# A change to a kernel

A Trainium2 kernel in raw Bass. Each change is traced through the code before it is run; then its result is given, and at the end why.

## The inputs

The reference program's inputs, by name, type and shape:

~~~text
x: float32 [3125, 256]
src: int32 [50000]
dst: int32 [50000]
edge_type_6: int32 [50000]
edge_type_64: int32 [50000]
node_type_3: int32 [3125]
L0_gnn_query_emb: float32 [256]
L0_gnn_Wq: float32 [256, 256]
L0_gnn_bq: float32 [256]
L0_gnn_Wk: float32 [256, 256]
L0_gnn_bk: float32 [256]
L0_gnn_Wv: float32 [256, 256]
L0_gnn_bv: float32 [256]
L0_gnn_rel_w: float32 [64, 64]
L0_gnn_Wo: float32 [256, 256]
L0_gnn_bo: float32 [256]
L0_gnn_gamma: float32 [256]
L0_gnn_beta: float32 [256]
L1_gnn_Wk: float32 [3, 256, 256]
L1_gnn_bk: float32 [3, 256]
L1_gnn_Wq: float32 [3, 256, 256]
L1_gnn_bq: float32 [3, 256]
L1_gnn_Wv: float32 [3, 256, 256]
L1_gnn_bv: float32 [3, 256]
L1_gnn_Wa: float32 [3, 256, 256]
L1_gnn_ba: float32 [3, 256]
L1_gnn_rel_pri: float32 [6, 4]
L1_gnn_rel_att: float32 [6, 4, 64, 64]
L1_gnn_rel_msg: float32 [6, 4, 64, 64]
L1_gnn_skip: float32 [3]
L1_gnn_ln_g: float32 [3, 256]
L1_gnn_ln_b: float32 [3, 256]
~~~

## The kernel

This version passes the check below. Parts that the changes do not touch are left out, as marked.

~~~python
import concourse.bass as bass
from concourse import mybir
from contextlib import ExitStack
FP = mybir.dt.float32
BF = mybir.dt.bfloat16
I32 = mybir.dt.int32
ALU = mybir.AluOpType
ACT = mybir.ActivationFunctionType
AX = mybir.AxisListType
N = 3125
E = 50000
D = 256
H = 4
DK = D // H
# ... lines 15 to 20 stand in the diff
NROW = -(-E // EW)
STEPS = NROW + NT - 1
Q = STEPS // 2
SLOTS = 2 * EW
U = 4
ITERS = STEPS // U
RING = 10
HOTS = 5
RING_BIT = 13
LAG = 2
C = H * NR
ACCW = D + NR
# ... lines 33 to 38 left out
class Tally:
    def __init__(self, eng, sem):
        self.eng, self.sem, self.n, self.at = eng, sem, 0, 0
    def done(self, ins):
        self.n += 1
        ins.then_inc(self.sem, 1)
        self.eng.wait_ge(self.sem, self.at + self.n)
    def turn(self, i, each):
        self.at, self.n = i * each, 0
def sbuf(ctx, nc, name, shape, dt):
    return ctx.enter_context(nc.sbuf_tensor(name, shape, dt))
def semaphores(ctx, nc, prefix):
    made = []
    def sem(name):
        made.append(nc.alloc_semaphore(prefix + name))
        return made[-1]
# ... lines 55 to 59 left out
class Persistent:
    def __init__(self, ctx, nc):
        self.ident = sbuf(ctx, nc, "ident_wide", [128, 132], FP)
        self.part = sbuf(ctx, nc, "part", [128, 1], FP)
# ... lines 64 to 86 left out
        self.Qs = sbuf(ctx, nc, "Qs", [128, NT, 3, D], BF)
# ... lines 88 to 96 left out
        self.S = sbuf(ctx, nc, f"S{layer}", [128, STEPS, 2, H], FP)
        self.W = sbuf(ctx, nc, f"W{layer}", [128, STEPS, 2, H], FP)
    def eye(self, n):
        return self.ident[0:n, 1:1 + n]
NU = 5
NIT = NT // NU
def back(u):
    return {0: 1, 1: 3}.get(u, 2)
def flat(ap):
    return ap.rearrange("p a b -> p (a b)")
def tile(t2d, t, width):
    return t2d[:, bass.ds(t * width, width)]
def loop(eng, count, body):
    body(0, True)
    with eng.Fori(1, count) as i:
        body(i, False)
def turns(eng, body):
    body(0, True, False)
    with eng.Fori(1, NIT - 1) as i:
        body(i, False, False)
    body(NIT - 1, False, True)
def row_bc(vec, n):
    return vec.rearrange("(a d) -> a d", a=1).partition_broadcast(n)
def order_phase(nc, g, src, dst, et6, et64):
    with ExitStack() as ctx:
        sb = lambda name, shape, dt: sbuf(ctx, nc, "r_" + name, shape, dt)
        sem = semaphores(ctx, nc, "r_")
        W2 = 400
        PE_ = E // W2
        QF = NROW // 2
# ... lines 127 to 133 left out
        after = sb("after", [PE_, W2], I32)
# ... lines 135 to 150 left out
        row = sb("row", [QF, SLOTS], FP)
# ... lines 152 to 169 left out
        waited = sem("waited")
        dve_own = sem("dve_own")
# ... lines 172 to 238 left out
        def _(dve):
# ... lines 240 to 251 left out
            with dve.If(sort > 0):
# ... lines 253 to 261 left out
                def turn(c, first):
# ... lines 263 to 290 left out
def setup_phase(nc, g, x):
    with ExitStack() as ctx:
        sb = lambda name, shape, dt: sbuf(ctx, nc, name, shape, dt)
        ps = lambda name, shape: ctx.enter_context(nc.psum_tensor(name, shape, FP))
        sem = semaphores(ctx, nc, "e_")
        lasti = sb("lasti", [1, NROW], I32)
        last = sb("last", [1, NROW], FP)
# ... lines 298 to 321 left out
        psA = ps("psA", [128, 512])
        psB = ps("psB", [128, 512])
        psC = ps("psC", [128, 512])
        psT = [ps(f"psT{n}", [128, 512]) for n in range(4)]
# ... lines 326 to 343 left out
        dve_own = sem("dve_own")
# ... lines 345 to 381 left out
        def _(pe):
# ... lines 383 to 394 left out
            for n, rows in enumerate((EF[:, 1], EF[:, 0], dloc, EF[:, 3])):
                rows = rows[:, :, :]
# ... lines 397 to 482 left out
def project_phase(nc, g, query, Wq, bq, Wk, bk, Wv, bv):
    with ExitStack() as ctx:
        sb = lambda name, shape, dt: sbuf(ctx, nc, name, shape, dt)
        sem = semaphores(ctx, nc, "")
        Wt = sb("p_W", [128, 2, 3, D], FP)
        bias = sb("p_bias", [P, 3 * D], FP)
        qe = sb("p_qe", [P, D], FP)
        stats = sb("p_stats", [P, NU, 6], FP)
        mv = sb("p_mv", [P, NU, 2], FP)
        std = sb("p_std", [P, NU], FP)
        rstd = sb("p_rstd", [P, NU], FP)
        norm = sb("p_norm", [P, NU, D], FP)
# ... lines 495 to 498 left out
        psT = [ctx.enter_context(nc.psum_tensor(f"p_psT{s}", [128, 512], FP)) for s in range(2)]
        psM = [[ctx.enter_context(nc.psum_tensor(f"p_psM{s}{c}", [128, 512], FP)) for c in range(2)] for s in range(2)]
        w_loaded = sem("p_w_loaded")
        var_ready = sem("p_var_ready")
        std_ready = sem("p_std_ready")
        norm_ready = sem("p_norm_ready")
# ... lines 505 to 515 left out
        waited = sem("p_waited")
        query_ready = sem("p_query_ready")
        dve_own = sem("p_dve_own")
        block = ctx.enter_context(nc.Block())
        HALF = 3 * D // 2
        X2, H2, Q2 = flat(g.X1[:, :, :]), flat(g.Hn[:, :, :]), g.Qs[0:P, :, :, :].rearrange("p t s d -> p (t s d)")
# ... lines 522 to 554 left out
            def turn(i, first, last):
                if not last:
                    moments(i + 1)
                for u in range(NU):
                    if not last:
                        relu(i + 1, u)
                    if u < NU - 1:
                        move(i, u + 1, first)
                    elif not last:
                        move(i + 1, 0, False)
                    split(i, u)
# ... lines 566 to 620 left out
            def turn(i, first, last):
                if not last:
                    moments(i + 1)
                for u in range(NU):
                    if not last:
                        normalise(i + 1, u, False)
                    move(i, u, first)
# ... lines 628 to 640 left out
            def turn_input(i, u, first):
                k = i * NU + u
                pe.wait_ge(enh_ready, k + 1)
                if not first or u >= 2:
                    pe.wait_ge(enhT_ready, k - back(u) + 1)
                for c in range(2):
                    ins = nc.tensor.transpose(psT[u % 2][:, c * P:(c + 1) * P], enh[:, u, c * 128:(c + 1) * 128],
                                              g.eye(P))
                ins.then_inc(enhT_in_psum, 1)
# ... lines 650 to 667 left out
def score_phase(nc, g, layer, table, rel_w):
    L = f"s{layer}_"
    with ExitStack() as ctx:
        sb = lambda name, shape, dt: sbuf(ctx, nc, L + name, shape, dt)
        sem = semaphores(ctx, nc, L)
        parts = 2 if layer == 0 else 1
# ... lines 674 to 677 left out
        hot = sb("hot", [P, U, parts * EW], BF)
# ... lines 679 to 688 left out
        waited = sem("waited")
# ... lines 690 to 698 left out
        dve_own = sem("dve_own")
# ... lines 700 to 756 left out
        def _(pe):
            if layer == 0:
                pe.wait_ge(rel_ready, 1)
            def look_up(i, first):
                for u in range(U):
# ... lines 762 to 766 left out
                    for f in range(2):
                        cols = slice(f * 128, f * 128 + 128)
# ... lines 769 to 814 left out
def softmax_phase(nc, g, layer):
    L = f"m{layer}_"
    rels = NR if layer == 1 else 1
    cols = H * rels
    XS, FS = 4, 2
    with ExitStack() as ctx:
        sb = lambda name, shape, dt: sbuf(ctx, nc, L + name, shape, dt)
        sem = semaphores(ctx, nc, L)
        row = lambda h: slice(h * SLOTS, (h + 1) * SLOTS)
# ... lines 824 to 860 left out
        dve_own = sem("dve_own")
# ... lines 862 to 1019 left out
def aggregate_phase(nc, g, layer):
    L = f"a{layer}_"
    with ExitStack() as ctx:
        sb = lambda name, shape, dt: sbuf(ctx, nc, L + name, shape, dt)
        sem = semaphores(ctx, nc, L)
        width = ACCW if layer == 0 else D
        turns = STEPS // RING
# ... lines 1027 to 1029 left out
        hot = sb("hot", [128, HOTS, 2, P], FP)
        psA = [ctx.enter_context(nc.psum_tensor(f"{L}psA{s}", [128, 512], FP)) for s in range(HOTS)]
# ... lines 1032 to 1067 left out
        def _(act):
# ... lines 1069 to 1074 left out
            def turn(i, first):
                for u in range(RING):
                    k = i * RING + u
                    act.wait_ge(diff_ready, k + 1)
                    if not first or u >= HOTS:
                        act.wait_ge(hot_ready, k - HOTS + 1)
                    nc.scalar.activation(dist[:, u % HOTS, :, :], diff[:, u % HOTS, :, :], ACT.Abs) \
                        .then_inc(dist_ready, 1)
                    if not (first and u == 0):
                        one_hot(k - 1, (u - 1) % HOTS, first and u - 1 < HOTS)
# ... lines 1085 to 1101 left out
        def _(dve):
# ... lines 1103 to 1111 left out
            def add(k, s, base, start):
# ... lines 1113 to 1115 left out
                nc.vector.tensor_tensor(acc2[:, bass.ds(base, width)], acc2[:, bass.ds(base, width)],
                                        psA[s][0:P, 0:width], ALU.add).then_inc(added, 1)
            def turn(i, first):
                at = node_tiles(i)
                for u in range(RING):
                    k = i * RING + u
                    dve.wait_ge(v_loaded[u], 16 * (i + 1))
                    if layer == 0:
                        nc.vector.tensor_tensor(v[:, u, :, D:ACCW], iota[:, :, 0:NR],
                                                ecol[:, bass.ds(k * 2, 2)].unsqueeze(2).to_broadcast([128, 2, NR]),
                                                ALU.is_equal)
                    rows = v[:, u, :, 0:D].rearrange("p f (h e) -> p f h e", h=H)
                    nc.vector.tensor_tensor(rows, rows,
                                            W3[:, bass.ds(k * 2 * H, 2 * H)].rearrange("p (f h) -> p f h", f=2)
                                            .unsqueeze(3).to_broadcast([128, 2, H, DK]),
                                            ALU.mult).then_inc(weighted, 1)
                    if not first or u >= LAG:
                        add(k - LAG, (u - LAG) % HOTS, at[u], first and u == LAG)
            loop(dve, turns, turn)
            at = node_tiles(turns)
            for u in range(LAG):
# ... lines 1137 to 1144 stand in the diff
        sem = semaphores(ctx, nc, "o_")
        Wt = sb("W", [128, 2, D], FP)
        bob, gab, beb = sb("bo", [P, D], FP), sb("gamma", [P, D], FP), sb("beta", [P, D], FP)
        types = g.Qs[:, :, :, :].rearrange("p t s d -> p (t s d)")[:, 0:2 * N].bitcast(I32)
        deg = sb("deg", [P, NT], FP)
        alone = sb("alone", [P, NT], FP)
# ... lines 1151 to 1156 left out
        stats = sb("stats", [P, NU, 6], FP)
        norm = sb("norm", [P, NU, D], FP)
        mv = sb("mv", [P, 2, NU, 2], FP)
        std = sb("std", [P, 2, NU], FP)
        rstd = sb("rstd", [P, 2, NU], FP)
        psT = [ctx.enter_context(nc.psum_tensor(f"o_psT{s}", [128, 512], FP)) for s in range(2)]
        psO = [ctx.enter_context(nc.psum_tensor(f"o_psO{s}", [128, 512], FP)) for s in range(NU)]
        loaded = sem("loaded")
# ... lines 1165 to 1169 left out
        out_in_psum = sem("out_in_psum")
        y_ready = sem("y_ready")
        hb_ready = sem("hb_ready")
        xb_ready = sem("xb_ready")
        stats_ready = [sem(f"stats_ready{n}") for n in range(2)]
        var_ready = [sem(f"var_ready{n}") for n in range(2)]
        std_ready = [sem(f"std_ready{n}") for n in range(2)]
        rstd_ready = [sem(f"rstd_ready{n}") for n in range(2)]
        gained = sem("gained")
        x1_ready = sem("x1_ready")
        norm_ready = sem("norm_ready")
        h_ready = sem("h_ready")
        waited = sem("waited")
        start_own = sem("start_own")
        block = ctx.enter_context(nc.Block())
        X2, H2, A2 = flat(g.X1[:, :, :]), flat(g.Hn[:, :, :]), flat(g.acc[:, :, :])
# ... lines 1186 to 1211 left out
        def _(act):
# ... lines 1213 to 1227 left out
            def turn(i, first, last):
                if not first:
                    deviation(i - 1, 1)
                deviation(i, 0)
                if not first:
                    relu(i - 1)
                if not last:
                    move(i + 1, False)
# ... lines 1236 to 1240 left out
        def _(pe):
            pe.wait_ge(loaded, 64)
            def turn_input(k, u, first):
                pe.wait_ge(msg_ready, k + 1)
                if not first or u >= 2:
                    pe.wait_ge(msgT_ready, k - back(u) + 1)
                for c in range(2):
                    ins = nc.tensor.transpose(psT[u % 2][:, c * P:(c + 1) * P], msg[:, u, c * 128:(c + 1) * 128],
                                              g.eye(P))
                ins.then_inc(msgT_in_psum, 1)
            def turn(i, first):
                turn_input(i * NU, 0, first)
                for u in range(NU):
                    k = i * NU + u
                    if u < NU - 1:
                        turn_input(k + 1, u + 1, first)
                    pe.wait_ge(msgT_ready, k + 1)
                    if not first:
                        pe.wait_ge(y_ready, k - NU + 1)
                    for c in range(2):
                        ins = nc.tensor.matmul(psO[u][0:P, 0:D], msgT[:, u, c, :], Wt[:, c, :],
                                               start=(c == 0), stop=(c == 1))
                    ins.then_inc(out_in_psum, 1)
            loop(pe, NIT, turn)
        @block.vector
        def _(dve):
# ... lines 1267 to 1273 stand in the diff
            dve.wait_ge(loaded, 64)
            def messages(i, first):
                dve.wait_ge(v_loaded, 16 * (i + 1))
                for u in range(NU):
# ... lines 1278 to 1280 left out
                    nc.vector.scalar_tensor_tensor(msg[:, u, :], v0[:, u, :], alone[:, bass.ds(k, 1)],
                                                   A2[:, bass.ds(k * ACCW, D)], ALU.mult, ALU.add).then_inc(msg_ready, 1)
            def moments(i, n, rows, ready):
                dve.wait_ge(ready, i * NU + NU)
                dve.sem_inc(waited, 1)
                for u in range(NU):
                    ins = nc.vector.bn_stats(stats[:, u, :], rows(u))
                ins.then_inc(stats_ready[n], 1)
                dve.wait_ge(stats_ready[n], i + 1)
                dve.sem_inc(waited, 1)
                for u in range(NU):
                    ins = nc.vector.bn_aggr(mv[:, n, u, :], stats[:, u, :])
                ins.then_inc(var_ready[n], 1)
            def invert(i, n):
                dve.wait_ge(std_ready[n], i + 1)
                nc.vector.reciprocal(rstd[:, n, :], std[:, n, :]).then_inc(rstd_ready[n], 1)
                dve.wait_ge(rstd_ready[n], i + 1)
            def normalise(i, first):
                invert(i, 1)
                for u in range(NU):
# ... lines 1301 to 1303 left out
                    nc.vector.tensor_scalar(norm[:, u, :], tile(X2, k, D), mv[:, 1, u, 0:1], rstd[:, 1, u:u + 1],
                                            ALU.subtract, ALU.mult).then_inc(norm_ready, 1)
            def turn(i, number):
                for u in range(NU):
                    k = i * NU + u
                    dve.wait_ge(out_in_psum, k + 1)
                    dve.wait_ge(hb_ready, k + 1)
                    nc.vector.tensor_tensor(y[:, u, :], psO[u][0:P, 0:D], hb[:, u, :], ALU.add).then_inc(y_ready, 1)
                moments(i, 0, lambda u: y[:, u, :], y_ready)
                if number != 0:
                    normalise(i - 1, number == 1)
                if number != NIT - 1:
                    messages(i + 1, False)
                invert(i, 0)
                for u in range(NU):
                    nc.vector.scalar_tensor_tensor(y[:, u, :], y[:, u, :], mv[:, 0, u, 0:1], gab[:, :],
                                                   ALU.subtract, ALU.mult).then_inc(gained, 1)
                for u in range(NU):
                    k = i * NU + u
                    dve.wait_ge(gained, k + 1)
                    dve.wait_ge(xb_ready, k + 1)
                    nc.vector.scalar_tensor_tensor(tile(X2, k, D), y[:, u, :], rstd[:, 0, u:u + 1], xb[:, u, :],
                                                   ALU.mult, ALU.add).then_inc(x1_ready, 1)
                moments(i, 1, lambda u: tile(X2, i * NU + u, D), x1_ready)
            messages(0, True)
            turn(0, 0)
            turn(1, 1)
            with dve.Fori(2, NIT - 1) as i:
                turn(i, None)
            turn(NIT - 1, NIT - 1)
            normalise(NIT - 1, False)
def typed_project_phase(nc, g, ty, Wk, bk, Wq, bq, Wv, bv, rel_att, rel_msg, rel_pri):
    with ExitStack() as ctx:
        sb = lambda name, shape, dt: sbuf(ctx, nc, "t_" + name, shape, dt)
        sem = semaphores(ctx, nc, "t_")
# ... lines 1339 to 1350 stand in the diff
        T = flat(g.acc[:, :, :])[:, 0:2 * NR * 2 * D].rearrange("p (s n) -> p s n", s=2)
        psH = ctx.enter_context(nc.psum_tensor("t_psH", [128, 512], FP))
        psM = [ctx.enter_context(nc.psum_tensor(f"t_psM{c}", [128, 512], FP)) for c in range(2)]
        psK = ctx.enter_context(nc.psum_tensor("t_psK", [128, 512], FP))
# ... lines 1355 to 1360 stand in the diff
        product_ready = sem("product_ready")
        qkv_ready = sem("qkv_ready")
        q1_ready = sem("q1_ready")
        rest_ready = sem("rest_ready")
# ... lines 1365 to 1368 left out
        rel_in_psum = sem("rel_in_psum")
        rel_by_dve = sem("rel_by_dve")
        rel_by_act = sem("rel_by_act")
        stored = [sem(f"stored{u}") for u in range(NU)]
# ... lines 1373 to 1379 stand in the diff
            return psR[m % 4][0:P, 0:NR * DK].rearrange("p (r e) -> p r e", r=NR)
        @block.sync
        def _(sp):
            for n, (W, b) in enumerate(((Wq, bq), (Wk, bk), (Wv, bv))):
# ... lines 1384 to 1390 stand in the diff
                                 rel[:, h, :, :].rearrange("r d e -> d r e")).then_inc(loaded, 16)
            for h in range(H):
                sp.dma_start(pri[(h % 2) * DK:(h % 2 + 1) * DK, h // 2, :],
                             rel_pri[:, h:h + 1].rearrange("r a -> a r").to_broadcast([DK, NR]),
                             allow_slow_non_contiguous=True).then_inc(loaded, 16)
            with sp.Fori(0, NIT) as i:
                for u in range(NU):
# ... lines 1398 to 1400 left out
                    sp.dma_start(table[:, bass.ds(k, 1), :], T[:, u % 2, :].rearrange("p (a n) -> p a n", a=1)) \
                        .then_inc(stored[u], 16)
            for u in range(NU):
                sp.wait_ge(stored[u], 16 * NIT)
        def table_slot_free(eng, i, u, first):
            if u >= 2:
                eng.wait_ge(stored[u - 2], 16 * (i + 1))
            elif not first:
                eng.wait_ge(stored[(u - back(u)) % NU], 16 * i)
        @block.gpsimd
        def _(pool):
            def stage(i, u, first):
                k = i * NU + u
                if not first or u >= 2:
                    pool.wait_ge(product_ready, k - back(u) + 1)
                nc.gpsimd.tensor_copy(types[:, u % 2, :], ty.hot[:, bass.ds(k * P, P)])
                nc.gpsimd.tensor_copy(hs[:, u % 2, :], tile(H2, k, D)).then_inc(hs_ready, 1)
            def body(i, first, last):
                for u in range(NU):
# ... lines 1420 to 1428 left out
                    nc.gpsimd.tensor_tensor(Q2[:, bass.ds(k * 3 * D + 2 * D, D)], rest[:, u % 2, :],
                                            Q2[:, bass.ds(k * 3 * D + D, D)], ALU.subtract).then_inc(q3_ready, 1)
# ... lines 1431 to 1433 left out
        def _(pe):
            pe.wait_ge(loaded, 16 * n_loads)
            pe.wait_ge(scaled, 1)
            def turn_input(i, u, first):
                k = i * NU + u
                if not (first and u == 0):
                    pe.wait_ge(hm_ready, k)
                pe.wait_ge(hs_ready, k + 1)
                for c in range(KC):
                    ins = nc.tensor.transpose(psH[:, c * P:(c + 1) * P], hs[:, u % 2, c * 128:(c + 1) * 128], g.eye(P))
                ins.then_inc(hT_in_psum, 1)
            def relate(k, s, start):
                pe.wait_ge(kvT_ready, k + 1)
                for m in range(2 * H):
# ... lines 1448 to 1451 left out
                    rows = slice((h % 2) * DK, (h % 2 + 1) * DK)
                    col = (m // H) * 2 + h // 2
                    nc.tensor.matmul(psR[m % 4][0:P, 0:NR * DK], kvT[rows, s, col * P:(col + 1) * P],
                                     R[rows, m // H, h // 2, :], start=True, stop=True).then_inc(rel_in_psum, 1)
            def body(i, first, last):
                for u in range(NU):
                    k = i * NU + u
                    pe.wait_ge(hm_ready, k + 1)
                    if not (first and u == 0):
# ... lines 1461 to 1467 stand in the diff
                                ins = nc.tensor.matmul(psM[b][0:P, 0:HALF], hm[:, u % 2, n, c * P:(c + 1) * P],
                                                       Wt[:, c, n, cols], start=False,
                                                       stop=(n == NTY - 1 and c == KC - 1))
                    ins.then_inc(product_ready, 1)
                    if not (first and u == 0):
                        relate(k - 1, 1 if u in (2, 4) else 0, first and u == 1)
                    if u < NU - 1:
                        turn_input(i, u + 1, first)
                    elif not last:
                        turn_input(i + 1, 0, False)
# ... lines 1478 to 1480 left out
                    for c in range(4):
                        ins = nc.tensor.transpose(psK[:, c * P:(c + 1) * P],
                                                  qkv[:, u % 2, D + c * 128:D + (c + 1) * 128], g.eye(P))
                    ins.then_inc(kvT_in_psum, 1)
            turn_input(0, 0, True)
            turns(pe, body)
            relate(NT - 1, 0, False)
        @block.vector
        def _(dve):
            dve.wait_ge(loaded, 16 * n_loads)
            for n in range(H // 2):
# ... lines 1492 to 1497 stand in the diff
                dve.wait_ge(hT_in_psum, k + 1)
                if not first or u >= 2:
                    dve.wait_ge(product_ready, k - back(u) + 1)
                row = ty.row[:, bass.ds(k * P, P)].unsqueeze(1).to_broadcast([128, KC, P])
                for n in range(NTY):
                    ins = nc.vector.scalar_tensor_tensor(hm[:, u % 2, n, :].rearrange("p (c n) -> p c n", c=KC), row,
                                                         float(n), psH[:, 0:KC * P].rearrange("p (c n) -> p c n", c=KC),
                                                         ALU.is_equal, ALU.mult)
                ins.then_inc(hm_ready, 1)
# ... lines 1507 to 1512 left out
            def body(i, first, last):
                for u in range(NU):
# ... lines 1515 to 1524 left out
                    if not first or u >= 2:
                        dve.wait_ge(rel_in_psum, 8 * (k - back(u)) + 8)
# ... lines 1527 to 1531 left out
        def _(act):
            def related(i, u, first):
                k = i * NU + u
                table_slot_free(act, i, u, first)
                for j in range(4):
                    act.wait_ge(rel_in_psum, 8 * k + 2 * j + 2)
                    nc.scalar.copy(rel_out(u % 2, 2 * j + 1), rel_in(2 * j + 1)).then_inc(rel_by_act, 1)
            def body(i, first, last):
                for u in range(NU):
                    k = i * NU + u
                    act.wait_ge(product_ready, k + 1)
                    if not first or u >= 2:
                        act.wait_ge(q3_ready, k - back(u) + 1)
                        act.wait_ge(kvT_in_psum, k - back(u) + 1)
# ... lines 1546 to 1549 left out
                    nc.scalar.copy(Q2[:, bass.ds(k * 3 * D, D)], qkv[:, u % 2, 0:D]).then_inc(q1_ready, 1)
# ... lines 1551 to 1555 left out
                    nc.scalar.copy(Q2[:, bass.ds(k * 3 * D + D, D)], rest[:, u % 2, :]).then_inc(q2_ready, 1)
            turns(act, body)
            related(NIT - 1, NU - 1, False)
def layer1_output_phase(nc, g, ty, Wa, ba, skip, ln_g, ln_b, out):
    with ExitStack() as ctx:
        sb = lambda name, shape, dt: sbuf(ctx, nc, "f_" + name, shape, dt)
# ... lines 1562 to 1570 stand in the diff
        has = sb("has", [P, NT], FP)
# ... lines 1572 to 1586 stand in the diff
        rstd = sb("rstd", [P, NU], FP)
        psT = [ctx.enter_context(nc.psum_tensor(f"f_psT{s}", [128, 512], FP)) for s in range(2)]
        psO = [ctx.enter_context(nc.psum_tensor(f"f_psO{s}", [128, 512], FP)) for s in range(2)]
        psG = [ctx.enter_context(nc.psum_tensor(f"f_psG{s}", [128, 512], FP)) for s in range(2)]
        psA = ctx.enter_context(nc.psum_tensor("f_psA", [128, 512], FP))
        loaded = sem("loaded")
        skip_exp = sem("skip_exp")
# ... lines 1594 to 1600 stand in the diff
        aggT_in_psum = sem("aggT_in_psum")
# ... lines 1602 to 1617 stand in the diff
        @block.sync
# ... lines 1619 to 1701 stand in the diff
            s.done(nc.vector.tensor_scalar(alone[:, :], has[:, :], -1.0, 1.0, ALU.mult, ALU.add))
            s.done(nc.vector.tensor_scalar(nrel[:, :], nrel[:, :], 1.0, None, ALU.max))
            s.done(nc.vector.reciprocal(rn[:, :], nrel[:, :]))
# ... lines 1705 to 1762 stand in the diff
        g = Persistent(ctx, nc)
        order_phase(nc, g, src, dst, et6, et64)
        setup_phase(nc, g, x)
        project_phase(nc, g, query, Wq0, bq0, Wk0, bk0, Wv0, bv0)
# ... lines 1767 to 1771 left out
        ty = Types(ctx, nc)
# ... lines 1773 to 1799 left out
~~~

## The check

Each version is built for the chip and then run in the instruction-level simulator with its race detector on. The run must end, and the outputs must be finite and agree with the reference within bounds. A version can fail by a data race, a semaphore race, a deadlock, NaN or inf, wrong values, a read of memory that it has not written, or a refusal by the build. The simulator fills memory that was never written with NaN and refuses most reads of bytes that still belong to an earlier tile.

## Change 1, to the kernel above

~~~diff
--- before.py
+++ after.py
@@ -15,6 +15,7 @@
 NR = 6
 NREL = 64
 NTY = 3
+TROWS = 3 * NTY
 P = 125
 NT = N // P
 EW = 256
@@ -1137,8 +1138,15 @@
                 add(STEPS - LAG + u, (RING - LAG + u) % HOTS, at[u], False)
 class Types:
     def __init__(self, ctx, nc):
-        self.hot = sbuf(ctx, nc, "type_hot", [NTY, N], FP)
+        self.hot = sbuf(ctx, nc, "type_hot", [TROWS, N], BF)
         self.row = sbuf(ctx, nc, "type_row", [128, N], BF)
+        self.of = sbuf(ctx, nc, "type_of", [TROWS, 1], FP)
+        self.later = sbuf(ctx, nc, "later", [TROWS, 2], FP)
+def split_rows(nc, t, ty, rows, out):
+    t.done(nc.vector.tensor_copy(out, rows))
+    for s in range(2):
+        t.done(nc.vector.scalar_tensor_tensor(rows, out, ty.later[:, s:s + 1], rows, ALU.mult, ALU.add))
+        t.done(nc.vector.tensor_copy(out, rows))
 def layer0_output_phase(nc, g, ty, Wo, bo, gamma, beta, node_type):
     with ExitStack() as ctx:
         sb = lambda name, shape, dt: sbuf(ctx, nc, "o_" + name, shape, dt)
@@ -1267,7 +1275,13 @@
             s = Tally(dve, start_own)
             dve.wait_ge(types_loaded, 16)
             s.done(nc.vector.tensor_copy(ty.row[:, :], types))
-            s.done(nc.vector.tensor_scalar(ty.hot[:, :], ty.row[0:NTY, :], g.part[0:NTY, :], None, ALU.is_equal))
+            part = g.part[0:TROWS, :]
+            for n in range(2):
+                s.done(nc.vector.tensor_scalar(ty.later[:, n:n + 1], part, (n + 1.0) * NTY, -1.0, ALU.is_ge, ALU.mult))
+            s.done(nc.vector.scalar_tensor_tensor(ty.of[:, :], ty.later[:, 0:1], float(NTY), part, ALU.mult, ALU.add))
+            s.done(nc.vector.scalar_tensor_tensor(ty.of[:, :], ty.later[:, 1:2], float(NTY), ty.of[:, :],
+                                                  ALU.mult, ALU.add))
+            s.done(nc.vector.tensor_scalar(ty.hot[:, :], ty.row[0:TROWS, :], ty.of[:, :], None, ALU.is_equal))
             s.done(nc.vector.tensor_copy(g.cnt[:, :, :], g.acc[:, :, D:ACCW]))
             s.done(nc.vector.reduce_sum(deg[:, :], g.cnt[:, :, :], axis=AX.X))
             s.done(nc.vector.tensor_scalar(alone[:, :], deg[:, :], 0.5, None, ALU.is_lt))
@@ -1339,12 +1353,13 @@
         HALF = 3 * D // 2
         KC = D // 128
         Wt = sb("W", [128, KC, NTY, 3 * D], FP)
-        bt = sb("b", [NTY, 3 * D], FP)
+        bt = sb("b", [TROWS, 3 * D], FP)
+        btp = sb("b_parts", [TROWS, 3 * D], BF)
         R = sb("R", [128, 2, H // 2, NR * DK], FP)
         pri = sb("pri", [128, H // 2, NR], FP)
         hm = sb("hm", [128, 2, NTY, KC * P], FP)
+        types = sb("types", [TROWS, 2, P], BF)
         hs = sb("hs", [P, 2, D], FP)
-        types = sb("types", [NTY, 2, P], FP)
         qkv = sb("qkv", [P, 2, 3 * D], FP)
         rest = sb("rest", [P, 2, D], FP)
         kvT = sb("kvT", [128, 2, 4 * P], FP)
@@ -1355,6 +1370,7 @@
         psR = [ctx.enter_context(nc.psum_tensor(f"t_psR{c}", [128, 512], FP)) for c in range(4)]
         loaded = sem("loaded")
         scaled = sem("scaled")
+        start_own = sem("start_own")
         hs_ready = sem("hs_ready")
         hT_in_psum = sem("hT_in_psum")
         hm_ready = sem("hm_ready")
@@ -1373,7 +1389,7 @@
         block = ctx.enter_context(nc.Block())
         H2, Q2 = flat(g.Hn[:, :, :]), g.Qs[0:P, :, :, :].rearrange("p t s d -> p (t s d)")
         table = g.kv1.rearrange("(t p r) d -> p t (r d)", p=P, r=NR)
-        n_loads = 3 * (NTY + 1) + 2 * H + H
+        n_loads = 3 * (NTY + 3) + 2 * H + H
         def rel_out(s, m):
             return T[:, s, :].rearrange("p (r c h e) -> p c h r e", r=NR, c=2, h=H)[:, m // H, m % H]
         def rel_in(m):
@@ -1384,7 +1400,8 @@
                 for ty_ in range(NTY):
                     sp.dma_start(Wt[:, :, ty_, n * D:(n + 1) * D], W[ty_].rearrange("(c k) n -> k c n", c=KC)) \
                         .then_inc(loaded, 16)
-                sp.dma_start(bt[:, n * D:(n + 1) * D], b).then_inc(loaded, 16)
+                for s in range(3):
+                    sp.dma_start(bt[s * NTY:(s + 1) * NTY, n * D:(n + 1) * D], b).then_inc(loaded, 16)
             for n, rel in enumerate((rel_att, rel_msg)):
                 for h in range(H):
                     sp.dma_start(R[(h % 2) * DK:(h % 2 + 1) * DK, n, h // 2, :].rearrange("d (r e) -> d r e", r=NR),
@@ -1461,7 +1478,7 @@
                         pe.wait_ge(qkv_ready, k)
                     for b in range(2):
                         cols = slice(b * HALF, (b + 1) * HALF)
-                        nc.tensor.matmul(psM[b][0:P, 0:HALF], types[:, u % 2, :], bt[:, cols],
+                        nc.tensor.matmul(psM[b][0:P, 0:HALF], types[:, u % 2, :], btp[:, cols],
                                          start=True, stop=False)
                         for n in range(NTY):
                             for c in range(KC):
@@ -1492,6 +1509,9 @@
                 keys = R[:, 0, n, :].rearrange("d (r e) -> d r e", r=NR)
                 ins = nc.vector.scalar_tensor_tensor(keys, keys, DK ** -0.5, pri[:, n, :].unsqueeze(2).to_broadcast([128, NR, DK]),
                                                      ALU.mult, ALU.mult)
+            t = Tally(dve, start_own)
+            split_rows(nc, t, ty, bt[:, :], btp[:, :])
+            ins = nc.vector.tensor_copy(bt[:, 0:1], btp[:, 0:1])
             ins.then_inc(scaled, 1)
             def mask(i, u, first):
                 k = i * NU + u
@@ -1562,9 +1582,10 @@
         sem = semaphores(ctx, nc, "f_")
         KC = D // 128
         Wt = sb("W", [128, KC, NTY, D], FP)
-        bt = sb("b", [NTY, D], FP)
-        gb = sb("gb", [NTY, 2 * D], FP)
-        gate = sb("gate", [NTY, 1], FP)
+        VW = 3 * D + 1
+        by_type = sb("by_type", [TROWS, VW], FP)
+        parts = sb("parts", [TROWS, VW], BF)
+        gate = by_type[:, 3 * D:VW]
         some = sb("some", [P, NT, NR], FP)
         nrel = sb("nrel", [P, NT], FP)
         rn = sb("rn", [P, NT], FP)
@@ -1572,15 +1593,16 @@
         alone = sb("alone", [P, NT], FP)
         alpha = sb("alpha", [P, NT], FP)
         keep = sb("keep", [P, NT], FP)
-        types = sb("types", [NTY, NU, P], FP)
+        types = sb("types", [TROWS, 2, NU, P], BF)
         agg = sb("agg", [P, NU, D], FP)
         free = g.Qs[:, :, :, :].rearrange("p t s d -> p (t s d)").bitcast(FP)
         n_am = NU * NTY * KC * P
         am = free[:, 0:n_am].rearrange("p (u n m) -> p u n m", u=NU, n=NTY)
         hk = sb("hk", [P, NU, D], FP)
         hx = sb("hx", [P, NU, D], FP)
-        y = free[0:P, n_am:n_am + NU * D].rearrange("p (u d) -> p u d", u=NU)
-        z = free[0:P, n_am + NU * D:n_am + 2 * NU * D].rearrange("p (u d) -> p u d", u=NU)
+        y, norm, z = [free[0:P, n_am + n * NU * D:n_am + (n + 1) * NU * D].rearrange("p (u d) -> p u d", u=NU)
+                      for n in range(3)]
+        gbs = free[0:P, n_am + 3 * NU * D:n_am + 3 * NU * D + 4 * D].rearrange("p (s d) -> p s d", s=2)
         stats = sb("stats", [P, NU, 6], FP)
         mv = sb("mv", [P, NU, 2], FP)
         std = sb("std", [P, NU], FP)
@@ -1594,7 +1616,7 @@
         gate_ready = sem("gate_ready")
         alpha_in_psum = sem("alpha_in_psum")
         scalars_ready = sem("scalars_ready")
-        types_ready = sem("types_ready")
+        types_ready = [sem(f"types_ready{n}") for n in range(2)]
         agg_ready = sem("agg_ready")
         hk_ready = sem("hk_ready")
         hx_ready = sem("hx_ready")
@@ -1602,16 +1624,19 @@
         am_ready = sem("am_ready")
         out_in_psum = sem("out_in_psum")
         gb_in_psum = sem("gb_in_psum")
+        gb_moved = sem("gb_moved")
         y_ready = sem("y_ready")
         var_ready = sem("var_ready")
         std_ready = sem("std_ready")
+        stats_ready = sem("stats_ready")
+        rstd_ready = sem("rstd_ready")
+        norm_ready = sem("norm_ready")
         scaled = sem("scaled")
         z_ready = sem("z_ready")
         result_ready = sem("result_ready")
         stored = sem("stored")
         waited = sem("waited")
         start_own = sem("start_own")
-        dve_own = sem("dve_own")
         block = ctx.enter_context(nc.Block())
         X2, H2, A2 = flat(g.X1[:, :, :]), flat(g.Hn[:, :, :]), flat(g.acc[:, :, :])
         outt = out.rearrange("(t p) d -> p t d", p=P)
@@ -1619,83 +1644,144 @@
         def _(sp):
             for n in range(NTY):
                 sp.dma_start(Wt[:, :, n, :], Wa[n].rearrange("(c k) n -> k c n", c=KC)).then_inc(loaded, 16)
-            sp.dma_start(bt[:, :], ba).then_inc(loaded, 16)
-            sp.dma_start(gb[:, 0:D], ln_g).then_inc(loaded, 16)
-            sp.dma_start(gb[:, D:2 * D], ln_b).then_inc(loaded, 16)
-            sp.dma_start(gate[:, :], skip.rearrange("(n a) -> n a", a=1)).then_inc(loaded, 16)
+            for s in range(3):
+                rows = slice(s * NTY, (s + 1) * NTY)
+                for n, vec in enumerate((ba, ln_g, ln_b)):
+                    sp.dma_start(by_type[rows, n * D:(n + 1) * D], vec).then_inc(loaded, 16)
+                sp.dma_start(by_type[rows, 3 * D:VW], skip.rearrange("(n a) -> n a", a=1)).then_inc(loaded, 16)
             with sp.Fori(0, NIT) as i:
                 sp.wait_ge(result_ready, i * NU + NU)
                 sp.dma_start(outt[:, bass.ds(i * NU, NU), :], z[:, :, :]).then_inc(stored, 16)
             sp.wait_ge(stored, 16 * NIT)
         @block.gpsimd
         def _(pool):
-            def turn(i, first):
-                for u in range(NU):
-                    k = i * NU + u
-                    if not first:
-                        pool.wait_ge(gb_in_psum, k - NU + 1)
-                    nc.gpsimd.tensor_copy(types[:, u, :], ty.hot[:, bass.ds(k * P, P)]).then_inc(types_ready, 1)
-            loop(pool, NIT, turn)
+            def place_types(n, i, u, done, first):
+                k = i * NU + u
+                if not first:
+                    pool.wait_ge(done, k - NU + 1)
+                nc.gpsimd.tensor_copy(types[:, n, u, :], ty.hot[:, bass.ds(k * P, P)]).then_inc(types_ready[n], 1)
+            def scale(i, u, first):
+                k = i * NU + u
+                pool.wait_ge(norm_ready, k + 1)
+                pool.wait_ge(gb_moved, k + 1)
+                if not first:
+                    pool.wait_ge(stored, 16 * i)
+                nc.gpsimd.tensor_tensor(z[:, u, :], norm[:, u, :], gbs[:, u % 2, 0:D], ALU.mult).then_inc(scaled, 1)
+                pool.wait_ge(scaled, k + 1)
+                nc.gpsimd.tensor_tensor(z[:, u, :], z[:, u, :], gbs[:, u % 2, D:2 * D], ALU.add).then_inc(z_ready, 1)
+            def turn(i, number):
+                for u in range(NU):
+                    if number != 0:
+                        scale(i - 1, u, number == 1)
+                    place_types(1, i, u, gb_in_psum, number == 0)
+                    if number != NIT - 1:
+                        place_types(0, i + 1, u, out_in_psum, False)
+            for u in range(NU):
+                place_types(0, 0, u, out_in_psum, True)
+            turn(0, 0)
+            turn(1, 1)
+            with pool.Fori(2, NIT - 1) as i:
+                turn(i, None)
+            turn(NIT - 1, NIT - 1)
+            for u in range(NU):
+                scale(NIT - 1, u, False)
         @block.scalar
         def _(act):
-            act.wait_ge(loaded, 16 * (NTY + 4))
-            nc.scalar.activation(gate[:, :], gate[:, :], ACT.Exp, scale=-1.0).then_inc(skip_exp, 1)
+            act.wait_ge(loaded, 16 * (NTY + 12))
+            nc.scalar.activation(gate, gate, ACT.Exp, scale=-1.0).then_inc(skip_exp, 1)
             act.wait_ge(scalars_ready, 1)
-            def turn(i, first):
-                for u in range(NU):
-                    k = i * NU + u
-                    if not first:
-                        act.wait_ge(aggT_in_psum, k - NU + 1)
-                        act.wait_ge(y_ready, k - NU + 1)
-                    nc.scalar.activation(agg[:, u, :], A2[:, bass.ds(k * ACCW, D)], ACT.Copy,
-                                         scale=rn[:, bass.ds(k, 1)]).then_inc(agg_ready, 1)
-                    nc.scalar.activation(hk[:, u, :], tile(H2, k, D), ACT.Copy, scale=keep[:, bass.ds(k, 1)]) \
-                        .then_inc(hk_ready, 1)
+            def inputs(i, u, first):
+                k = i * NU + u
+                if not first:
+                    act.wait_ge(aggT_in_psum, k - NU + 1)
+                    act.wait_ge(y_ready, k - NU + 1)
+                nc.scalar.activation(agg[:, u, :], A2[:, bass.ds(k * ACCW, D)], ACT.Copy,
+                                     scale=rn[:, bass.ds(k, 1)]).then_inc(agg_ready, 1)
+                nc.scalar.activation(hk[:, u, :], tile(H2, k, D), ACT.Copy, scale=keep[:, bass.ds(k, 1)]) \
+                    .then_inc(hk_ready, 1)
+            def move_factors(i, u, first):
+                k = i * NU + u
+                act.wait_ge(gb_in_psum, k + 1)
+                if not first or u >= 2:
+                    act.wait_ge(z_ready, k - back(u) + 1)
+                nc.scalar.copy(gbs[:, u % 2, :], psG[u % 2][0:P, :]).then_inc(gb_moved, 1)
+            def turn(i, number):
+                for u in range(NU):
+                    if number != NIT - 1:
+                        inputs(i + 1, u, False)
+                    if number != 0:
+                        move_factors(i - 1, u, number == 1)
                 act.wait_ge(var_ready, i + 1)
                 nc.scalar.activation(std[:, :], mv[:, :, 1], ACT.Sqrt, bias=g.eps[0:P, :]).then_inc(std_ready, 1)
-            loop(act, NIT, turn)
+            for u in range(NU):
+                inputs(0, u, True)
+            turn(0, 0)
+            turn(1, 1)
+            with act.Fori(2, NIT - 1) as i:
+                turn(i, None)
+            turn(NIT - 1, NIT - 1)
+            for u in range(NU):
+                move_factors(NIT - 1, u, False)
         @block.tensor
         def _(pe):
             pe.wait_ge(gate_ready, 1)
             for k in range(NT):
-                ins = nc.tensor.matmul(psA[0:P, k:k + 1], ty.hot[:, k * P:(k + 1) * P], gate[:, :], start=True, stop=True)
+                ins = nc.tensor.matmul(psA[0:P, k:k + 1], ty.hot[:, k * P:(k + 1) * P], parts[:, 3 * D:VW],
+                                       start=True, stop=True)
             ins.then_inc(alpha_in_psum, 1)
-            def turn(i, first):
-                for u in range(NU):
-                    k = i * NU + u
-                    pe.wait_ge(agg_ready, k + 1)
-                    if not first or u >= 2:
-                        pe.wait_ge(am_ready, k - back(u) + 1)
+            def turn_input(i, u, first):
+                k = i * NU + u
+                pe.wait_ge(agg_ready, k + 1)
+                if not first or u >= 2:
+                    pe.wait_ge(am_ready, k - back(u) + 1)
+                for c in range(KC):
+                    ins = nc.tensor.transpose(psT[u % 2][:, c * P:(c + 1) * P], agg[:, u, c * 128:(c + 1) * 128],
+                                              g.eye(P))
+                ins.then_inc(aggT_in_psum, 1)
+            def norm_factors(i, u, first):
+                k = i * NU + u
+                if not first or u >= 2:
+                    pe.wait_ge(gb_moved, k - back(u) + 1)
+                pe.wait_ge(types_ready[1], k + 1)
+                nc.tensor.matmul(psG[u % 2][0:P, :], types[:, 1, u, :], parts[:, D:3 * D],
+                                 start=True, stop=True).then_inc(gb_in_psum, 1)
+            def transform(i, u, first):
+                k = i * NU + u
+                pe.wait_ge(am_ready, k + 1)
+                if not first or u >= 2:
+                    pe.wait_ge(y_ready, k - back(u) + 1)
+                pe.wait_ge(types_ready[0], k + 1)
+                nc.tensor.matmul(psO[u % 2][0:P, 0:D], types[:, 0, u, :], parts[:, 0:D],
+                                 start=True, stop=False)
+                for n in range(NTY):
                     for c in range(KC):
-                        ins = nc.tensor.transpose(psT[u % 2][:, c * P:(c + 1) * P], agg[:, u, c * 128:(c + 1) * 128],
-                                                  g.eye(P))
-                    ins.then_inc(aggT_in_psum, 1)
-                for u in range(NU):
-                    k = i * NU + u
-                    pe.wait_ge(am_ready, k + 1)
-                    if not first or u >= 2:
-                        pe.wait_ge(y_ready, k - back(u) + 1)
-                    pe.wait_ge(types_ready, k + 1)
-                    nc.tensor.matmul(psO[u % 2][0:P, 0:D], types[:, u, :], bt[:, :], start=True, stop=False)
-                    for n in range(NTY):
-                        for c in range(KC):
-                            ins = nc.tensor.matmul(psO[u % 2][0:P, 0:D], am[:, u, n, c * P:(c + 1) * P], Wt[:, c, n, :],
-                                                   start=False, stop=(n == NTY - 1 and c == KC - 1))
-                    ins.then_inc(out_in_psum, 1)
-                for u in range(NU):
-                    k = i * NU + u
-                    if not first or u >= 2:
-                        pe.wait_ge(z_ready, k - back(u) + 1)
-                    nc.tensor.matmul(psG[u % 2][0:P, :], types[:, u, :], gb[:, :], start=True, stop=True) \
-                        .then_inc(gb_in_psum, 1)
-            loop(pe, NIT, turn)
+                        ins = nc.tensor.matmul(psO[u % 2][0:P, 0:D], am[:, u, n, c * P:(c + 1) * P], Wt[:, c, n, :],
+                                               start=False, stop=(n == NTY - 1 and c == KC - 1))
+                ins.then_inc(out_in_psum, 1)
+            def turn(i, number):
+                for u in range(NU):
+                    transform(i, u, number == 0)
+                    if number != NIT - 1:
+                        turn_input(i + 1, u, False)
+                    if number != 0:
+                        norm_factors(i - 1, u, number == 1)
+            for u in range(NU):
+                turn_input(0, u, True)
+            turn(0, 0)
+            turn(1, 1)
+            with pe.Fori(2, NIT - 1) as i:
+                turn(i, None)
+            turn(NIT - 1, NIT - 1)
+            for u in range(NU):
+                norm_factors(NIT - 1, u, False)
         @block.vector
         def _(dve):
             s = Tally(dve, start_own)
-            t = Tally(dve, dve_own)
             dve.wait_ge(skip_exp, 1)
-            s.done(nc.vector.tensor_scalar(gate[:, :], gate[:, :], 1.0, None, ALU.add))
-            nc.vector.reciprocal(gate[:, :], gate[:, :]).then_inc(gate_ready, 1)
+            s.done(nc.vector.tensor_scalar(gate, gate, 1.0, None, ALU.add))
+            s.done(nc.vector.reciprocal(gate, gate))
+            split_rows(nc, s, ty, by_type[:, :], parts[:, :])
+            dve.sem_inc(gate_ready, 1)
             s.done(nc.vector.tensor_scalar(some[:, :, :], g.cnt[:, :, :], 0.5, None, ALU.is_ge))
             s.done(nc.vector.reduce_sum(nrel[:, :], some[:, :, :], axis=AX.X))
             s.done(nc.vector.tensor_scalar(has[:, :], nrel[:, :], 0.5, None, ALU.is_ge))
@@ -1705,58 +1791,60 @@
             dve.wait_ge(alpha_in_psum, 1)
             s.done(nc.vector.tensor_copy(alpha[:, :], psA[0:P, 0:NT]))
             nc.vector.tensor_scalar(keep[:, :], alpha[:, :], -1.0, 1.0, ALU.mult, ALU.add).then_inc(scalars_ready, 1)
-            def turn(i, first):
-                t.turn(i, 3)
+            def mask(i, u, first):
+                k = i * NU + u
+                dve.wait_ge(aggT_in_psum, k + 1)
+                if not first:
+                    dve.wait_ge(out_in_psum, k - NU + 1)
+                row = ty.row[:, bass.ds(k * P, P)].unsqueeze(1).to_broadcast([128, KC, P])
+                for n in range(NTY):
+                    ins = nc.vector.scalar_tensor_tensor(am[:, u, n, :].rearrange("p (c n) -> p c n", c=KC), row,
+                                                         float(n),
+                                                         psT[u % 2][:, 0:KC * P].rearrange("p (c n) -> p c n", c=KC),
+                                                         ALU.is_equal, ALU.mult)
+                ins.then_inc(am_ready, 1)
+            def finish(i):
                 for u in range(NU):
                     k = i * NU + u
-                    dve.wait_ge(aggT_in_psum, k + 1)
-                    if not first:
-                        dve.wait_ge(out_in_psum, k - NU + 1)
-                    row = ty.row[:, bass.ds(k * P, P)].unsqueeze(1).to_broadcast([128, KC, P])
-                    for n in range(NTY):
-                        ins = nc.vector.scalar_tensor_tensor(am[:, u, n, :].rearrange("p (c n) -> p c n", c=KC), row,
-                                                             float(n),
-                                                             psT[u % 2][:, 0:KC * P].rearrange("p (c n) -> p c n", c=KC),
-                                                             ALU.is_equal, ALU.mult)
-                    ins.then_inc(am_ready, 1)
+                    dve.wait_ge(z_ready, k + 1)
+                    dve.wait_ge(hx_ready, k + 1)
+                    nc.vector.scalar_tensor_tensor(z[:, u, :], z[:, u, :], has[:, bass.ds(k, 1)], hx[:, u, :],
+                                                   ALU.mult, ALU.add).then_inc(result_ready, 1)
+            def turn(i, first, last):
                 for u in range(NU):
                     k = i * NU + u
                     dve.wait_ge(out_in_psum, k + 1)
                     dve.wait_ge(hk_ready, k + 1)
                     nc.vector.scalar_tensor_tensor(y[:, u, :], psO[u % 2][0:P, 0:D], alpha[:, bass.ds(k, 1)], hk[:, u, :],
                                                    ALU.mult, ALU.add).then_inc(y_ready, 1)
+                    if not last:
+                        mask(i + 1, u, False)
+                dve.wait_ge(y_ready, i * NU + NU)
+                dve.sem_inc(waited, 1)
+                for u in range(NU):
+                    ins = nc.vector.bn_stats(stats[:, u, :], y[:, u, :])
+                ins.then_inc(stats_ready, 1)
+                dve.wait_ge(stats_ready, i + 1)
+                dve.sem_inc(waited, 1)
+                for u in range(NU):
+                    ins = nc.vector.bn_aggr(mv[:, u, :], stats[:, u, :])
+                ins.then_inc(var_ready, 1)
+                if not first:
+                    finish(i - 1)
                 for u in range(NU):
                     k = i * NU + u
                     nc.vector.scalar_tensor_tensor(hx[:, u, :], tile(H2, k, D), alone[:, bass.ds(k, 1)], tile(X2, k, D),
                                                    ALU.mult, ALU.add).then_inc(hx_ready, 1)
-                dve.wait_ge(y_ready, i * NU + NU)
-                dve.sem_inc(waited, 1)
-                for u in range(NU):
-                    ins = nc.vector.bn_stats(stats[:, u, :], y[:, u, :])
-                t.done(ins)
-                dve.sem_inc(waited, 1)
-                for u in range(NU):
-                    ins = nc.vector.bn_aggr(mv[:, u, :], stats[:, u, :])
-                ins.then_inc(var_ready, 1)
                 dve.wait_ge(std_ready, i + 1)
-                t.done(nc.vector.reciprocal(rstd[:, :], std[:, :]))
-                for u in range(NU):
-                    ins = nc.vector.tensor_scalar(y[:, u, :], y[:, u, :], mv[:, u, 0:1], rstd[:, u:u + 1],
-                                                  ALU.subtract, ALU.mult)
-                t.done(ins)
-                if not first:
-                    dve.wait_ge(stored, 16 * i)
-                for u in range(NU):
-                    k = i * NU + u
-                    dve.wait_ge(gb_in_psum, k + 1)
-                    nc.vector.tensor_tensor(y[:, u, :], y[:, u, :], psG[u % 2][0:P, 0:D], ALU.mult).then_inc(scaled, 1)
-                    dve.wait_ge(scaled, k + 1)
-                    nc.vector.tensor_tensor(z[:, u, :], y[:, u, :], psG[u % 2][0:P, D:2 * D], ALU.add).then_inc(z_ready, 1)
-                    dve.wait_ge(z_ready, k + 1)
-                    dve.wait_ge(hx_ready, k + 1)
-                    nc.vector.scalar_tensor_tensor(z[:, u, :], z[:, u, :], has[:, bass.ds(k, 1)], hx[:, u, :],
-                                                   ALU.mult, ALU.add).then_inc(result_ready, 1)
-            loop(dve, NIT, turn)
+                nc.vector.reciprocal(rstd[:, :], std[:, :]).then_inc(rstd_ready, 1)
+                dve.wait_ge(rstd_ready, i + 1)
+                for u in range(NU):
+                    nc.vector.tensor_scalar(norm[:, u, :], y[:, u, :], mv[:, u, 0:1], rstd[:, u:u + 1],
+                                            ALU.subtract, ALU.mult).then_inc(norm_ready, 1)
+            for u in range(NU):
+                mask(0, u, True)
+            turns(dve, turn)
+            finish(NIT - 1)
 def gnn(nc, x, src, dst, et6, et64, node_type, query, Wq0, bq0, Wk0, bk0, Wv0, bv0, rel_w, Wo, bo, gamma, beta,
         Wk1, bk1, Wq1, bq1, Wv1, bv1, Wa, ba, rel_pri, rel_att, rel_msg, skip, ln_g, ln_b, out):
     with ExitStack() as ctx:
~~~

### Trace

1. Hunks in order.
   - `TROWS` = 9.
   - `Types`: `hot` becomes [9, N] BF, with new `of` and `later`; `split_rows` is new.
   - Layer 0 start: fills `ty.later`, `ty.of` and `ty.hot`.
   - Typed projection: `bt` has 9 rows, `btp` and `types` are BF, plus `start_own`, `n_loads`, three bias loads per matrix and a new carrier for `scaled`.
   - Layer 1 output buffers: `by_type`, `parts`, `types` [9, 2, NU, P], and `norm`, `z`, `gbs` in the Qs bytes.
   - Layer 1 output semaphores: `types_ready[2]`, `gb_moved`, `stats_ready`, `rstd_ready`, `norm_ready`; `dve_own` goes.
   - Layer 1 output engines: the Pool, ACT, PE and DVE streams are rewritten as a software pipeline with NIT = 5.

2. Are the nine rows arithmetically right? `later[:, n]` = (p >= 3(n+1)) * -1, so rows 0-2 hold (0, 0), rows 3-5 (-1, 0) and rows 6-8 (-1, -1). `of` = p + 3*later0 + 3*later1 gives 0,1,2 three times. `ty.row` has 128 partitions, so `ty.row[0:TROWS]` is filled by the preceding `s.done`. Each step there is a `done`, so read-after-write on VectorE is waited for.

3. `split_rows`: out = bf16(b). At s=0, rows 3-8 become b - hi and `out` is recast. At s=1, rows 6-8 become b - hi - mid, and `out` is recast. A one-hot over 9 rows therefore sums hi + mid + lo, near fp32. The gate column is split after its reciprocal and goes through the same sum. Values hold.

4. Operand legality. The bias matmul has both operands BF ([9,125] and [9,384], or [9,256]); the later ones in its group have both FP. Each matmul is uniform, all write fp32 PSUM, and only the first has `start=True`. The moving width of 512 fits one bank. VectorE casts are SBUF to SBUF. In the layer 1 output GpSimd touches only `types`, `ty.hot`, `norm`, `gbs` and `z`, none in PSUM.

5. Typed projection counts: per matrix 3 W + 3 b = 6, times 3 = 18, plus 8 + 4 = 30 = `3 * (NTY + 3) + 2 * H + H`. Is R still covered by `scaled`? The key products lose their own increment, but they precede five `done` instructions and the final `tensor_copy(bt[:, 0:1], btp[:, 0:1])` on the in-order VectorE. PE waits `scaled`, so `btp` and R are both written. The copy writes `bt`, which nobody reads afterwards. `types` reuse keeps its `product_ready` wait.

6. Space. `hot` drops from 12500 to 6250 bytes per partition; `later` and `of` add 12. The projection adds 1536 and saves 500. Layer 1 output swaps 3076 for 3076 + 1538, with `types` 2500 either way. Every phase after `Types` is smaller. The Qs view holds 25*768/2 = 9600 fp32. `am` 3750 + three of 1280 = 7590, + `gbs` 1024 = 8614, which fits without overlap. PSUM: 2+2+2+1 = 7 banks, unchanged.

7. Layer 1 start. ACT waits 16*15 = 240; loads are 3 + 3*4 = 15. The Exp writes nine gate rows, then `skip_exp`, two `done`s, `split_rows` ending in a `done`, then `dve.sem_inc(gate_ready, 1)`. Could that sequencer increment run ahead of the data? The skill page on PSUM warns that such an increment is not a completion signal, but the last `done` has waited on `start_own`, so the data has landed. PE inherits the Wt loads through the same chain.

8. `types`. Set 0 for (1,u) waits `out_in_psum >= u+1`; for (2,u), `>= 6+u`. Set 1 for (1,u) waits `gb_in_psum >= u+1`. Each set has its own ready semaphore with one producer, so counts cannot mix even though Pool interleaves the sets. PE reads (k) after `types_ready[n] >= k+1`.

9. Two-slot rings. The previous user of slot u%2 is k-1 for u=0, k-3 for u=1, else k-2, which is `back`. psG waits `gb_moved`, gbs waits `z_ready`, psO waits `y_ready`, psT waits `am_ready`. For k=5 (u=0) psO waits `y_ready >= 5`; for k=6, `>= 4`. All match.

10. Deadlock on first trips? Prologue: ACT inputs(0), PE turn_input(0,u), DVE mask(0,u); psT slot 0 at u=2 waits `am_ready >= 1`, met. Turn 0: transform(0,0) → y(0,0) → ACT inputs(1,0) (`y_ready >= 1`, `aggT >= 1`) → turn_input(1,0) → mask(1,0). ACT then takes `var_ready >= 1`, DVE `std_ready`, norm(0). Turn 1: norm_factors(0,0) has `types_ready[1]` from Pool turn 0; ACT moves it; Pool scale(0,0) follows. norm_factors(0,2) waits `gb_moved >= 1`, met by move_factors(0,0), and move_factors(0,2) waits `z_ready >= 1`, met by scale(0,0).

11. Middle trip i=2: DVE finish(1) waits `z_ready` up to 10. Pool scale(1,u) needs `norm_ready` from turn 1, `gb_moved` from ACT before its `var_ready` wait, and `stored >= 16`. That store needs `result_ready >= 5`, from finish(0) in DVE turn 1. No cycle. Last: turn 4 skips mask(5), inputs(5) and set 0 of 5; norm_factors(4), move_factors(4), scale(4) and finish(4) follow. Totals reach 25 and `stored` 80.

12. `norm` reuse: norm(i) is written after finish(i-1), which waited every `z_ready` of i-1, so Pool has read it. `z`: scale(i) waits `stored >= 16*i`. `mv` and `std`: bn_aggr(i+1) follows `std_ready(i)`, and ACT's next write follows `var_ready(i+1)`, issued after the waited reciprocal. `am[:, u]` waits `out_in_psum`; `hk` waits `y_ready`; `agg` waits `aggT_in_psum`.

13. Same-engine cases without a wait include these: y(i+1,0) overwrites what norm(i,0) read, and hx(i,u) overwrites what finish(i-1,u) read. Both are write-after-read on VectorE, each with four other instructions between. The skill page on PSUM calls the VectorE queue strict FIFO, and the page on VectorE describes a start after the earlier pipe empties; the latter's hazard warning concerns read-after-write. The earlier read therefore precedes the write. Every read-after-write is waited for: `y_ready`, `stats_ready`, `std_ready`, `rstd_ready`, `hx_ready`; Pool waits `scaled` before rereading `z`.

14. Weighing: no wrong count, missing producer or cycle was found. The riskiest accesses are the unwaited overwrites of `y` and `hx`, closed by VectorE's FIFO order. The riskiest cross-engine one is Pool's rewrite of `z`, closed by `pool.wait_ge(stored, 16 * i)`. The forecast is that the version passes, with residual doubt on how the detector treats step 13.

Verdict before the run: it passes the check (chance of passing: 82 in 100).

### Result

The version failed with a data race.

~~~text
RaceCondition: Single-core race (core 0)
WRITE(Qs) without proper synchronization with prior op READ(Qs) which is DVE instruction #3296, but this WRITE is only synchronized with DVE instructions through #3295.
Prior Instruction I-10335 : DVE TensorScalarPtr wait:S[f_rstd_ready]>=1 out=[dt.float32@Qs_set+5030:[[9600, 125], [1, 256]]] in=[dt.float32@Qs_set+3750:[[9600, 125], [1, 256]], dt.float32@f_mv_set:[[10, 125], [1, 1]], dt.float32@f_rstd_set:[[5, 125], [1, 1]]] op0=AluOpType.subtract reverse0=False op1=AluOpType.mult reverse1=False apply_transpose=False is_tensor_scalar_addr=False is_scalar_tensor_tensor=False is_tensor_tensor_scan=False negate_second_output=False  update:S[f_norm_ready]++1
Current Instruction I-10351 : DVE TensorScalarPtr out=[dt.float32@Qs_set+3750:[[9600, 125], [1, 256]]] in=[dt.float32@f_psO0_set:[[512, 125], [1, 256]], dt.float32@f_alpha_set:R[DVE_tmp_10354][[25, 125], [1, 1]], dt.float32@f_hk_set:[[1280, 125], [1, 256]]] op0=AluOpType.mult reverse0=False op1=AluOpType.add reverse1=False apply_transpose=False is_tensor_scalar_addr=False is_scalar_tensor_tensor=True is_tensor_tensor_scan=False negate_second_output=False  update:S[f_y_ready]++1
~~~

## Why change 1 failed

Another version passed the same check. Against the failing version:

~~~diff
--- before.py
+++ after.py
@@ -1815,6 +1815,8 @@
                     k = i * NU + u
                     dve.wait_ge(out_in_psum, k + 1)
                     dve.wait_ge(hk_ready, k + 1)
+                    if not first:
+                        dve.wait_ge(norm_ready, k - NU + 1)
                     nc.vector.scalar_tensor_tensor(y[:, u, :], psO[u % 2][0:P, 0:D], alpha[:, bass.ds(k, 1)], hk[:, u, :],
                                                    ALU.mult, ALU.add).then_inc(y_ready, 1)
                     if not last:
@@ -1833,6 +1835,8 @@
                     finish(i - 1)
                 for u in range(NU):
                     k = i * NU + u
+                    if not first:
+                        dve.wait_ge(result_ready, k - NU + 1)
                     nc.vector.scalar_tensor_tensor(hx[:, u, :], tile(H2, k, D), alone[:, bass.ds(k, 1)], tile(X2, k, D),
                                                    ALU.mult, ALU.add).then_inc(hx_ready, 1)
                 dve.wait_ge(std_ready, i + 1)
~~~

The pair is `norm(0,0)` and `y(1,0)`. In `turn`, the normalisation reads `y[:, u, :]` (Qs+3750) and now writes a separate `norm` (Qs+5030 = 3750 + 1280). The next turn writes `y[:, 0, :]` after waiting only on `out_in_psum` and `hk_ready`.

At trip 1, neither depends on a norm instruction. `transform(1,0)` needs `y_ready` and masks from turn 0, and `inputs(1,0)` needs `y_ready >= 1`. The last VectorE completion observed is the reciprocal, through `rstd_ready` (#3295); the read is #3296.

In the passing kernel `t.done(ins)` followed the in-place normalisation, and the later reads of `y` were followed by waits on `scaled` and `z_ready`.

Hunk 1 adds `dve.wait_ge(norm_ready, k - NU + 1)`. Hunk 2 does the same, with `result_ready`, for `hx`, which `finish(i - 1)` reads; that pair is not named by the message and is likely a second race.

The deciding rule comes from the message: VectorE program order alone does not order an earlier read before a later write. The Trainium skill calls VectorE strict FIFO, and its measured stale data are read-after-write. Here four more instructions lie between, so likely only the checker objects. On that reading the waits silence the check.

The trace in hindsight. Step 13 went wrong. It named both pairs, then closed them with "The earlier read therefore precedes the write". It assumed that the race detector credits VectorE's FIFO order. Nothing printed before the run supports that: the old `t.done(ins)` after the in-place normalisation guards a read-after-write, but it also ordered that read of `y` before every later write, and the change drops it. Searching for any chain from `norm_ready` to the wait on `out_in_psum` or `hk_ready` at trip 1, u = 0, finds none.

The old `hx` was protected too: in the next turn PE waited on `am_ready` and `y_ready` from VectorE instructions issued after the last read of `hx`, and this came back to VectorE through `out_in_psum` before `hx` was rewritten. The new placement right after `finish(i - 1)` loses this. The passing version waits in both places.

Step 12 reached a true result for `mv` with a thin reason. `std_ready` covers only ScalarE's read; norm's read of `mv` is ordered by `dve.wait_ge(y_ready, i * NU + NU)`. Step 14 rested on step 13.

To carry over. When an in-place step on VectorE is split so that its source buffer is only read, and the `done` wait behind it is dropped, look for a completion wait or a chain through another engine between that read and the next trip's write. Under this race detector, same-engine order does not close it.
